# A change to a kernel

A Trainium2 kernel in raw Bass. Each change is traced through the code before it is run; then its result is given, and at the end why.

## The inputs

From the reference program:

~~~python
kernel_name = 'mk_perceiver_d2_seqx_r2_5acb4f'
~~~

The reference program's inputs, by name, type and shape:

~~~text
x: float32 [32, 32, 512]
ctx_1024: float32 [32, 257, 512]
L0_xattn_Wq: float32 [512, 512]
L0_xattn_bq: float32 [512]
L0_xattn_Wk: float32 [512, 512]
L0_xattn_bk: float32 [512]
L0_xattn_Wv: float32 [512, 512]
L0_xattn_bv: float32 [512]
L0_xattn_Wo: float32 [512, 512]
L0_xattn_bo: float32 [512]
L0_attn_Wq: float32 [512, 512]
L0_attn_Wk: float32 [512, 512]
L0_attn_Wv: float32 [512, 512]
L0_attn_gate_w: float32 [512, 512]
L0_attn_gate_b: float32 [512]
L0_attn_p_w: float32 [512, 512]
L0_attn_p_b: float32 [512]
L0_attn_out_w: float32 [512, 512]
L0_attn_out_b: float32 [512]
L0_attn_clock_w: float32 [512, 16]
L0_attn_clock_b: float32 [16]
L0_attn_ln1_g: float32 [512]
L0_attn_ln1_b: float32 [512]
L0_attn_ln2_g: float32 [512]
L0_attn_ln2_b: float32 [512]
L0_attn_mlp_w1: float32 [512, 2048]
L0_attn_mlp_b1: float32 [2048]
L0_attn_mlp_w2: float32 [2048, 512]
L0_attn_mlp_b2: float32 [512]
L0_ffn_Wg: float32 [512, 2048]
L0_ffn_bg: float32 [2048]
L0_ffn_Wu: float32 [512, 2048]
L0_ffn_bu: float32 [2048]
L0_ffn_Wd: float32 [2048, 512]
L0_ffn_bd: float32 [512]
L0_ffn_Wq: float32 [512, 512]
L0_ffn_keys: float32 [4, 64, 2, 64]
L0_ffn_down_embed: float32 [2048, 512]
L0_ffn_up_embed: float32 [2048, 512]
L1_xattn_ln_g: float32 [512]
L1_xattn_ln_b: float32 [512]
L1_xattn_Wq: float32 [512, 1024]
L1_xattn_Wkv: float32 [512, 2048]
L1_xattn_Wm: float32 [512, 1024]
L1_xattn_Wo: float32 [1024, 512]
L1_xattn_bo: float32 [512]
L1_attn_A: float32 [128]
L1_attn_Wb: float32 [512, 128]
L1_attn_bb: float32 [128]
L1_attn_Wc: float32 [128, 512]
L1_attn_bc: float32 [512]
L1_attn_Wd: float32 [512, 512]
L1_attn_bd: float32 [512]
L1_attn_Wdelta: float32 [512, 128]
L1_attn_bdelta: float32 [128]
L1_ffn_fast_b: float32 [16, 16]
L1_ffn_w_fc: float32 [2048, 512]
L1_ffn_w_proj: float32 [512, 2048]
L1_ffn_u: float32 [2048, 16]
L1_ffn_v: float32 [16, 512]
L1_ffn_gate: float32 []
~~~

## The kernel

This version passes the check below. Parts that the changes do not touch are left out, as marked.

~~~python
import numpy as np
import concourse.bass as bass
from concourse import mybir
from contextlib import ExitStack
B, L, D = 32, 32, 512
N = B * L
M = 257
KT_ = D // 128
TT = N // 128
C2 = N // 512
F = 2048
NQ = F // 512
TOPK = int(2 * np.log(L))
NKEYS, NEXP, PH = 64, 2048, 4
# ... lines 15 to 23 left out
def constant_tables():
    p = np.arange(128)
    tabs = {}
    tabs["ident"] = np.eye(128)
    l = np.arange(32)
    f = np.concatenate([np.arange(17), np.arange(1, 16)])
    ang = 2 * np.pi * np.outer(l, f) / 32
    base = np.where(np.arange(32)[None, :] < 17, np.cos(ang), np.sin(ang))
    tabs["dft"] = np.kron(np.eye(4), base)
# ... lines 33 to 39 stand in the diff
        rot[i + 1, i] = 1.0
    tabs["rot"] = rot.T
    fr = np.exp(-np.arange(16, dtype=np.float32) * np.float32(np.log(10000.0) / 16))
# ... lines 43 to 53 stand in the diff
    dc[0, ::32] = 32.0
    tabs["dc"] = dc
    ex = np.zeros((128, 512))
    for c in range(512):
        ex[c // 32, c] = 1.0
    tabs["expand"] = ex
    tabs["eps"] = np.full((128, 1), EPS)
    tabs["eps2"] = np.full((128, 1), EPS * EPS)
# ... lines 62 to 64 left out
TABLE_AT, at = {}, 0
# ... lines 66 to 74 left out
COLUMN_AT, at = {}, 0
# ... lines 76 to 79 left out
def perceiver(nc, dram, out):
# ... lines 81 to 86 left out
    with ctx:
        def sb(name, shape, dt=f32):
            return ctx.enter_context(nc.sbuf_tensor(name, shape, dt))
        def sem(name):
            return ctx.enter_context(nc.semaphore(name))
        consts = sb("consts", [128, TABLE_COLS])
        cols = sb("cols", [128, COLUMN_COLS])
        def tab(name, rows=128):
            a, n = TABLE_AT[name]
            return consts[0:rows, a:a + n]
        def col(name, i=0, rows=128):
            a = COLUMN_AT[name] + i
            return cols[0:rows, a:a + 1]
# ... lines 100 to 107 stand in the diff
                return until_last.enter_context(nc.sbuf_tensor(name, shape, f32))
            Y = shared("Y", [128, 4, N])
            XN = shared("XN", [128, 4, N])
            H = shared("H", [128, 2, 4, N])
            arena = shared("arena", [128, 6, 4, 512])
            RN = 17640
            R = shared("R", [128, RN])
# ... lines 115 to 146 left out
        def region(spec, base=R, limit=RN):
            got, at = {}, 0
            for name, shape in spec:
                n = int(np.prod(shape))
                ap = base[:, at:at + n]
                if len(shape) == 2:
                    ap = ap.rearrange("p (a b) -> p a b", a=shape[0])
                elif len(shape) == 3:
                    ap = ap.rearrange("p (a b c) -> p a b c", a=shape[0], b=shape[1])
                got[name] = ap
                at += n
            assert at <= limit, (at, limit)
            return got
        banks = [ctx.enter_context(nc.psum_tensor(f"bank{i}", [128, 512], f32)) for i in range(8)]
        act_bank_full, act_bank_free = sem("act_bank_full"), sem("act_bank_free")
        dve_bank_full, dve_bank_free = sem("dve_bank_full"), sem("dve_bank_free")
# ... lines 163 to 172 left out
        cx_ready, top_ready, topexp_ready = sem("cx_ready"), sem("top_ready"), sem("topexp_ready")
        w_ready, w_stored, m_loaded, mt_ready, m_zero = (sem("w_ready"), sem("w_stored"), sem("m_loaded"),
                                                         sem("mt_ready"), sem("m_zero"))
# ... lines 176 to 182 stand in the diff
            "d_xhi", "d_xlo", "d_phi", "d_plo", "d_kv",
            "e_a", "e_sp", "e_cum", "e_exp", "e_hh", "f_abs", "f_wp", "f_wf", "f_yhi",
            "f_ylo", "f_used", "f_hi", "f_q", "f_lo")}
# ... lines 186 to 193 left out
        UA, UV = Units(banks[0:4]), Units(banks[4:8])
        loads, slot_of, load_no, uses = [], {}, {}, [0] * 6
        turn = [0]
# ... lines 197 to 218 left out
        turn[0] = 0
# ... lines 220 to 249 left out
        turn[0] = 0
# ... lines 251 to 260 left out
        RA = region([("m", (TT, 128)), ("mt", (TT, 128)), ("qs", (2, 512)), ("C", (1, 8)), ("cx", (8, 4)),
                     ("st", (8, 6)), ("mv", (8, 2)), ("cr", (1, 32)), ("v8", (1, 8)), ("i8", (1, 8)), ("e8", (1, 8)),
                     ("fi8", (1, 8)),
                     ("eq", (6, 32)), ("w2", (2, 32)), ("bq", (1, 512)), ("bk", (1, 512))])
        xtm, ctm = XN[:, :, :].rearrange("p a b -> p (a b)").rearrange("p (t d) -> p t d", t=8), \
# ... lines 266 to 273 stand in the diff
                     ("t8", (PH, 8)), ("na", (2, PH, 8)), ("z", (1, 4)), ("rz", (1, 4)), ("ge", (PH, 8)), ("rs", (PH, 8)),
                     ("sd", (8, 64)), ("sel", (PH, 64))])
        RT = RC
        CWQ = XN[:, 2:4].rearrange("p a b -> p (a b)").rearrange("p (k n) -> p k n", k=4)
        hid_raw = R[:, 16384:16384 + 1024].rearrange("p (i n) -> p i n", i=2)
        SJ = [H[:, 0], H[:, 1], XN]
        R2 = R[:, 10304:14400]
        RD = region([("tail", (8, 128)), ("vtail", (1, 1024)), ("pt", (4, 512))], base=R2, limit=4096)
        RD["vt"] = Y[:, :, :]
        kts = [R[:, 5152 * i:5152 * i + 5152].rearrange("p (o i m) -> p o i m", o=8, i=2) for i in range(2)]
        RDm = region([("m256", (8, 32)), ("c256", (4, 32))], base=R[:, 14400:15592], limit=1192)
        RDa = region([("p", (4, 612)), ("kv", (2, 8, 64))], base=arena[:, 2:4, :, :].rearrange("p s a b -> p (s a b)"), limit=4096)
        XNf = XN[:, :, :].rearrange("p a b -> p (a b)")
        RDx = region([("o", (8, CT)), ("q", (2, 8, 64)), ("ptail", (1, 512)), ("aot", (2, 256))], base=XNf, limit=4096)
        OUT1 = RDx["o"]
        LND = dict(sq=R2.rearrange("p (c n) -> p c n", c=2),
# ... lines 290 to 298 stand in the diff
            keys = kts[bb // 2 % 2].rearrange("p o i m -> p o (i m)")
            return keys[:, :, 289 * (bb % 2):289 * (bb % 2) + 289]
# ... lines 301 to 304 left out
        RE = region([("dl", (1, N)), ("bb", (1, N)), ("z", (2, N)), ("t", (2, N)), ("reset", (1, N)), ("hh", (1, N)),
# ... lines 306 to 327 left out
        def ch(c):
            return slice(512 * c, 512 * c + 512)
        def cs(cc):
            return slice(CT * cc, CT * cc + CT)
        def tl(t):
            return slice(128 * t, 128 * t + 128)
        block = ctx.enter_context(nc.Block())
        @block.tensor
        def _(pe):
            stage = [0]
            mm = nc.tensor.matmul
# ... lines 339 to 342 left out
            def open_act(key):
                u = UA.new(key)
                if u >= 4:
                    pe.wait_ge(act_bank_free, u - 3)
                return UA.banks[u % 4]
            def open_dve(key):
                u = UV.new(key)
                if u >= 4:
                    pe.wait_ge(dve_bank_free, u - 3)
                return UV.banks[u % 4]
            def on_act(key):
                pe.wait_ge(act_bank_free, UA.at[key] + 1)
            def on_dve(key):
                pe.wait_ge(dve_bank_free, UV.at[key] + 1)
# ... lines 357 to 418 left out
            for o in range(4):
                for c in range(C2):
                    b = open_act(("av", o, c))
                    linear(b[:, :], W("av"), tl(o), LQ, ch(c)).then_inc(act_bank_full, 1)
# ... lines 423 to 433 left out
            for c in range(C2):
                normed(pe, 0, c)
                b = open_act(("clock", c))
                for k in range(4):
                    last = mm(b[0:16, :], RB["cw"][:, k, :], XN[:, k, ch(c)], start=(k == 0), stop=(k == 3))
                last.then_inc(act_bank_full, 1)
            for w in ("bq", "bk", "bg", "bp"):
                weight(w)
            def project(o, names):
                for w in names:
# ... lines 444 to 491 stand in the diff
                for k in range(4):
# ... lines 493 to 510 stand in the diff
                    linear(b[:, :], W("bo"), tl(o), RB["ot"], ch(c)).then_inc(dve_bank_full, 1)
            free_after_dve("bo")
# ... lines 513 to 650 left out
                        last = nc.tensor.transpose(b[:, tl(g)], probs(bb, g, 128 * blk, 128), tab("ident"))
# ... lines 652 to 657 left out
            def weighted(bb):
# ... lines 659 to 661 left out
                def part(lhs, rhs, first, row, stop):
                    for g in range(4):
                        for c in range(4):
                            a = 128 * (4 * (g // 2) + c) + 64 * (g % 2)
                            last = mm(b[32 * c:32 * c + 32, 64 * g:64 * g + 64], lhs[:, 128 * g + 32 * c:128 * g + 32 * c + 32],
                                      rhs[:, a:a + 64], start=(first and g == 0), stop=stop, tile_position=(row, 32 * c),
                                      skip_group_check=True)
# ... lines 669 to 831 left out
            def step(ins):
                ins.then_inc(step_sem, 1)
                steps[0] += 1
                eng.wait_ge(step_sem, steps[0])
# ... lines 836 to 839 left out
        def _(act):
            end_stage, step = common(act, act_step)
            fn = nc.scalar.activation
            def unit(key):
                u = UA.at[key]
                act.wait_ge(act_bank_full, u + 1)
                return UA.banks[u % 4]
            def copy_out(dst, src):
                fn(dst, src, ACT.Copy).then_inc(act_bank_free, 1)
# ... lines 849 to 890 left out
            fn(RA["e8"][0:32, 0, 0:TOPK], RA["v8"][0:32, 0, 0:TOPK], ACT.Exp, bias=small[0:32, 8:9],
               accum_out=small[0:32, 9:10]).then_inc(topexp_ready, 1)
# ... lines 893 to 895 left out
            for o in range(4):
                for c in range(C2):
                    b = unit(("av", o, c))
                    fn(LK[:, o, ch(c)], b[:, :], ACT.Identity, bias=col("L0_xattn_bv", o)).then_inc(act_bank_free, 1)
            end_stage()
            layernorm(0)
            for c in range(C2):
                b = unit(("clock", c))
                fn(RB["ck"][0:16, 0, ch(c)], b[0:16, :], ACT.Identity, bias=col("clock_b", 0, 16)).then_inc(act_bank_free, 1)
            act.wait_ge(act_bank_free, UA.at[("clock", C2 - 1)] + 1)
            def log1pexp(z, t, done):
                step(fn(t, z, ACT.Abs))
                step(fn(t, t, ACT.Exp, scale=-1.0))
                fn(t, t, ACT.Ln, bias=tab("one")[0:z.shape[0], :]).then_inc(done, 1)
            log1pexp(RB["ck"][0:16, 0, :], RB["t"][0:16, 0, :], S["b_ckln"])
            def gates_in(o):
                for w, dst, bias in (("bg", gate_buf, "L0_attn_gate_b"), ("bp", p_buf, "L0_attn_p_b")):
# ... lines 913 to 950 stand in the diff
                split_high(n)
                if n < C2:
                    normed(act, 1, n)
                    fn(xn_high[:, :, ch(n)], XN[:, :, ch(n)], ACT.Copy).then_inc(S["x_high"], 1)
            for j in range(NQ):
                for o in range(4):
                    for c in range(C2):
                        n = 8 * j + 2 * o + c
                        b = unit(("b1", j, o, c))
                        if n >= 2:
                            act.wait_ge(S["h_low"], n - 1)
                        fn(hid_raw[:, n % 2], b[:, :], ACT.Gelu, bias=col("L0_attn_mlp_b1", 4 * j + o)).then_inc(act_bank_free, 1)
                        act.wait_ge(act_bank_free, UA.at[("b1", j, o, c)] + 1)
                        fn(hid_high[:, o, ch(c)], hid_raw[:, n % 2], ACT.Copy).then_inc(S["h_high"], 1)
# ... lines 965 to 972 left out
            for c in range(C2):
                fn(y_high[:, :, ch(c)], Y[:, :, ch(c)], ACT.Copy).then_inc(S["x_high"], 1)
            for t in range(TT):
                copy_out(RC["sim"][:, t, :], unit(("sim", t))[:, :])
            def hidden_high(u):
                j, o, c = u // 8, u // 2 % 4, u % 2
                vrow(("cu", j, o, c))
                fn(hid_high[:, o, ch(c)], RC["s"][:, u % 4, :], ACT.Copy).then_inc(S["h_high"], 1)
            for j in range(NQ):
                for o in range(4):
                    for c in range(C2):
                        u = 8 * j + 2 * o + c
                        b = unit(("cg", j, o, c))
                        if u >= 4:
                            act.wait_ge(S["h_low"], 32 + u - 3)
                        fn(RC["s"][:, u % 4, :], b[:, :], ACT.Silu, bias=col("L0_ffn_bg", 4 * j + o)
                           ).then_inc(act_bank_free, 1)
                        if 2 * o + c:
                            hidden_high(u - 1)
                    if o % 2 == 0:
                        act.wait_ge(S["c_topin"], 2 * j + o // 2 + 1)
                        fn(RT["rep"], RT["rep"], ACT.Exp)
                        fn(RT["sd"], RT["sd"], ACT.Exp).then_inc(S["c_topexp"], 1)
# ... lines 996 to 998 left out
                hidden_high(8 * j + 7)
                split_high(piece_no[(("cg", j), 3)] + PIECES)
# ... lines 1001 to 1014 stand in the diff
                if pr:
                    act.wait_ge(act_bank_full, UA.at[("mem", pr - 1, OT1 - 1)] + 1)
                fn(cth[:, :, :, :], ct if pr else ct_first, ACT.Copy).then_inc(S["d_chi"], 1)
# ... lines 1018 to 1022 left out
            def d_piece_high(n):
                if n < 4 * len(GROUPS):
# ... lines 1025 to 1028 left out
                    fn(dp_high[:, n % 4], W(name)[:, :, tl(n % 4)], ACT.Copy).then_inc(S["d_phi"], 1)
            def exponentials(bb):
                for g in range(4):
# ... lines 1032 to 1034 left out
                    if bb >= 2:
                        act.wait_ge(dve_bank_full, UV.at[("ptail", bb // 2 - 1)] + 1)
                    else:
                        act.wait_ge(S["d_zero"], 2)
                    fn(RDa["p"][:, g, 320 * (bb % 2):320 * (bb % 2) + 289], b[:, 0:289], ACT.Exp, bias=small[:, 16 + x:17 + x], scale=HD1 ** -0.5,
                       accum_out=small[:, 24 + x:25 + x]).then_inc(act_bank_free, 1)
# ... lines 1041 to 1157 left out
        def _(dve):
            end_stage, step = common(dve, dve_step)
            v = nc.vector
            def unit(key):
                u = UV.at[key]
                dve.wait_ge(dve_bank_full, u + 1)
                return UV.banks[u % 4]
            def on_act(key):
                dve.wait_ge(act_bank_free, UA.at[key] + 1)
            def stored(key):
                dve.wait_ge(dve_bank_free, UV.at[key] + 1)
# ... lines 1169 to 1184 left out
            def add_to_stream(key, o, c, bias=None):
                b = unit(key)
                x = XT[:, o, ch(c)]
                if bias is None:
                    v.tensor_tensor(x, b[:, :], x, ALU.add).then_inc(dve_bank_free, 1)
                else:
                    v.scalar_tensor_tensor(x, b[:, :], bias, x, ALU.add, ALU.add).then_inc(dve_bank_free, 1)
            def split_low(n):
                if n < len(pieces):
                    name, o = pieces[n]
                    dve.wait_ge(S["w_high"], n + 1)
                    v.tensor_tensor(piece_low[:, n % PIECES], W(name)[:, :, tl(o)], piece_high[:, n % PIECES].bitcast(f32),
                                    ALU.subtract).then_inc(S["w_low"], 1)
            def down(name, bias, j):
                for c in range(C2):
                    for o in range(4):
                        add_to_stream((name, j, c, o), o, c, col(bias, o) if j == 0 else None)
# ... lines 1202 to 1209 stand in the diff
            step(last)
            for t in range(TT):
# ... lines 1212 to 1214 left out
            step(v.reciprocal(small[:, 0:8], small[:, 0:8]))
# ... lines 1216 to 1218 left out
            for t in range(TT):
                b = unit(("ldq", t))
                v.tensor_copy(LQ[:, :, tl(t)], b[:, :].rearrange("p (k n) -> p k n", k=4)).then_inc(dve_bank_free, 1)
            for t in range(TT):
                on_act(("qf", t))
                b = unit(("kf", t))
                v.tensor_tensor_reduce(out=RA["qs"][:, t % 2, :], in0=RA["qs"][:, t % 2, :], in1=b[:, :], scale=1.0, scalar=0.0,
                                       op0=ALU.mult, op1=ALU.add, accum_out=RA["C"][:, 0, t:t + 1]).then_inc(dve_bank_free, 1)
            dve.wait_ge(dve_bank_free, UV.at[("kf", TT - 1)] + 1)
            dve.wait_ge(in_consts, 32)
            v.tensor_tensor(RA["cx"], RA["C"][:, 0, :].unsqueeze(2).to_broadcast([128, 8, 4]),
                            tab("own_batch").unsqueeze(1).to_broadcast([128, 8, 4]), ALU.mult).then_inc(cx_ready, 1)
            b = unit("corr")
            cr, v8, i8, e8, fi8 = (RA[n][0:32, 0, :] for n in ("cr", "v8", "i8", "e8", "fi8"))
            v.tensor_copy(cr, b[0:32, 0:32]).then_inc(dve_bank_free, 1)
            dve.wait_ge(dve_bank_free, UV.at["corr"] + 1)
# ... lines 1235 to 1237 left out
            v.tensor_scalar(small[0:32, 8:9], v8[:, 0:1], -1.0, None, ALU.mult).then_inc(top_ready, 1)
# ... lines 1239 to 1241 left out
            eq = RA["eq"][0:32, :, :]
# ... lines 1243 to 1251 left out
                for c in range(C2):
                    add_to_stream(("ao", o, c), o, c, col("L0_xattn_bo", o))
# ... lines 1254 to 1259 stand in the diff
            for c in range(C2):
                v.scalar_tensor_tensor(RB["ck"][0:16, 0, ch(c)], RB["ck"][0:16, 0, ch(c)], 0.0, RB["t"][0:16, 0, ch(c)],
                                       ALU.max, ALU.add).then_inc(S["b_clock"], 1)
# ... lines 1263 to 1277 stand in the diff
                step(v.tensor_tensor_scan(t1, reset[:, 0, :], t0, 0.0, ALU.mult, ALU.subtract))
                v.tensor_scalar(t1, t1, -60.0, 50.0, ALU.max, ALU.min).then_inc(S["b_gcs"], 1)
                on_act(("bp", o, C2 - 1))
                pv3 = p.rearrange("p (b l) -> p b l", **byb)
# ... lines 1282 to 1315 stand in the diff
                    v.scalar_tensor_tensor(Y[:, o, ch(c)], b[:, :], col("L0_attn_out_b", o), Y[:, o, ch(c)], ALU.add, ALU.add
                                           ).then_inc(dve_bank_free, 1)
# ... lines 1318 to 1326 left out
            for j in range(NQ):
                for o in range(4):
                    for c in range(C2):
                        n = 8 * j + 2 * o + c
                        dve.wait_ge(S["h_high"], n + 1)
                        v.tensor_tensor(hid_low[:, o, ch(c)], hid_raw[:, n % 2], hid_high[:, o, ch(c)].bitcast(f32), ALU.subtract
                                        ).then_inc(S["h_low"], 1)
# ... lines 1334 to 1341 left out
            def route(t):
# ... lines 1343 to 1386 left out
                step(v.tensor_tensor(RC["Tx"][:, t].rearrange("p h x -> p (h x)"), e[:, 0:128], e[:, 128:256], ALU.add))
# ... lines 1388 to 1397 left out
                v.tensor_copy(RC["Ey"][:, t], RT["sd"][:, 4:8, :])
                v.tensor_tensor(RC["Ex"][:, t], RT["sd"][:, 0:4, 0:32], rz.to_broadcast([128, PH, 32]), ALU.mult
                                ).then_inc(S["c_fac"], 1)
            def hidden_low(u):
                j, o, c = u // 8, u // 2 % 4, u % 2
                dve.wait_ge(S["h_high"], 32 + u + 1)
                v.tensor_tensor(hid_low[:, o, ch(c)], RC["s"][:, u % 4, :], hid_high[:, o, ch(c)].bitcast(f32), ALU.subtract
                                ).then_inc(S["h_low"], 1)
            for j in range(NQ):
                for o in range(4):
                    for c in range(C2):
# ... lines 1409 to 1411 left out
                        v.scalar_tensor_tensor(RC["s"][:, u % 4, :], b[:, :], col("L0_ffn_bu", 4 * j + o), RC["s"][:, u % 4, :],
                                               ALU.add, ALU.mult).then_inc(dve_bank_free, 1)
# ... lines 1414 to 1419 left out
                        split_low(piece_no[(("cu", j), o)] + PIECES)
                hidden_low(8 * j + 7)
# ... lines 1422 to 1444 stand in the diff
                if n >= 2:
                    dve.wait_ge(dve_bank_full, UV.at[("pt", (n - 2) // TT, (n - 2) % TT)] + 1)
                last = v.tensor_tensor(pj, flat[:, 0:512], flat[:, 512:1024], ALU.add)
                if j == NQ - 1:
                    step(last)
                    last = v.tensor_tensor(pj[:, 511:512], pj[:, 511:512], RC["xv"][:, 0, t:t + 1], ALU.add)
                last.then_inc(S["c_p"], 1)
            def weigh(j, t):
# ... lines 1453 to 1455 left out
                v.tensor_tensor(x, b[:, :].rearrange("p (e n) -> p e n", e=4), x, ALU.mult).then_inc(dve_bank_free, 1)
# ... lines 1457 to 1561 left out
            reset = RE["reset"]
# ... lines 1563 to 1570 left out
            dl, bbar, cum, tt = RE["dl"][:, 0, :], RE["bb"][:, 0, :], RE["z"][:, 1, :], RE["t"][:, 1, :]
# ... lines 1572 to 1654 left out
        def _(pool):
# ... lines 1656 to 1660 left out
            for o in range(4):
                for i, w in enumerate(("bq", "bk")):
                    pool.wait_ge(act_bank_free, UA.at[(w, o, C2 - 1)] + 1)
                    pool.wait_ge(dve_bank_full, UV.at[("r" + w, o, C2 - 1)] + 1)
                    x3 = H[:, 0, i, :].rearrange("p (b l) -> p b l", l=L)
                    g.tensor_tensor(x3, x3, tab("cos").unsqueeze(1).to_broadcast([128, B, L]), ALU.mult).then_inc(S["b_cos"], 1)
# ... lines 1667 to 1669 left out
            for t in range(TT):
                i = t % 2
                tf = RT["tf"][:, i]
                pool.wait_ge(S["c_fac"], t + 1)
# ... lines 1674 to 1683 left out
                step(g.tensor_tensor(eqf[:, 0:1024], eqf[:, 0:1024], eqf[:, 1024:2048], ALU.add))
                step(g.tensor_tensor(eqf[:, 0:512], eqf[:, 0:512], eqf[:, 512:1024], ALU.add))
                step(g.tensor_tensor(RC["Ry"][:, t].rearrange("p h x -> p (h x)"), eqf[:, 0:256], eqf[:, 256:512], ALU.add))
                g.tensor_scalar(RC["Ry"][:, t], RC["Ry"][:, t], -1.0, 8.0, ALU.mult, ALU.add).then_inc(S["c_dense"], 1)
            pool.wait_ge(dve_bank_full, UV.at[("cu", NQ - 1, 3, C2 - 1)] + 1)
# ... lines 1689 to 1711 stand in the diff
            g.memset(RDa["p"], 0.0).then_inc(S["d_zero"], 1)
            pool.wait_ge(S["d_zero"], 2)
            pool.wait_ge(act_bank_free, UA.at["m256"] + 1)
            for pr in range(PAIRS):
# ... lines 1716 to 1718 left out
                elif pr >= 2:
                    pool.wait_ge(act_bank_full, UA.at[("sc", 2 * (pr - 2) + 1, 3)] + 1)
                if pr:
                    pool.wait_ge(dve_bank_full, UV.at[("vtail", pr - 1, 1)] + 1)
# ... lines 1723 to 1870 left out
    columns = np.zeros((128, COLUMN_COLS), np.float32)
# ... lines 1872 to 1910 left out
~~~

## The check

Each version is built for the chip and then run in the instruction-level simulator with its race detector on. The run must end, and the outputs must be finite and agree with the reference within bounds. A version can fail by a data race, a semaphore race, a deadlock, NaN or inf, wrong values, a read of memory that it has not written, or a refusal by the build. The simulator fills memory that was never written with NaN and refuses most reads of bytes that still belong to an earlier tile. The race detector takes semaphore waits and drains, with what follows from them, as order. Queue order serves between TensorE's matmuls and transposes, except in the row-tile case below; on another engine it does not order a compute instruction's write after an earlier compute instruction's read, whatever the distance. It also counts as data races, when nothing orders them, two engines on one PSUM bank and 32-partition quadrant, reads included; two matmuls from different row tiles of one tiling mode into one bank and quadrant; and two Pool instructions in which different Q7 cores both read or both write the same 16 partitions, the cores being counted from each operand's start partition. A wait on an engine's compute instruction covers its earlier compute instructions. Most reads of SBUF or PSUM bytes last written under another tensor's name are refused, padding included.

## Change 1, to the kernel above

~~~diff
--- before.py
+++ after.py
@@ -33,7 +33,8 @@
     wf = np.where((f == 0) | (f == 16), 1.0, 2.0)
     tabs["corr"] = np.tile((base * wf[None, :]).T / (32 * 512), (4, 1))
     tabs["own_batch"] = (p[:, None] // 32 == np.arange(4)[None, :]) * 1.0
-    tabs["head_ones"] = np.kron(np.eye(4), np.ones((32, 32)))
+    tabs["head_sum"] = (p[:, None] // 32 == np.arange(32)[None, :]) * 1.0
+    tabs["head_spread"] = (p[:, None] % 32 == p[None, :] // 32) * 1.0
     rot = np.zeros((128, 128))
     for i in range(0, 128, 2):
         rot[i, i + 1] = -1.0
@@ -43,11 +44,9 @@
     th = (np.arange(32, dtype=np.float32)[None, :] * fr[:, None]).astype(np.float32)
     tabs["cos"] = np.cos(th)[(p % 32) // 2]
     tabs["sin"] = np.sin(th)[(p % 32) // 2]
-    ok = (p[:, None] // 32 == p[None, :] // 32) & (p[:, None] <= p[None, :])
-    tabs["causal"] = np.where(ok, 0.0, -2.0 ** 99)
+    tabs["causal"] = np.where(p[:, None] % 32 <= np.arange(32)[None, :], 0.0, -2.0 ** 99)
     tabs["mean_ones"] = np.full((128, 128), 1.0 / D)
     tabs["hid_ones"] = np.full((128, 128), 1.0 / F)
-    tabs["ones"] = np.ones((128, 32))
     tabs["iota"] = np.tile(np.arange(64.0), (128, 1))
     tabs["rank"] = np.tile(8.0 - np.arange(8.0), (128, 1))
     dc = np.zeros((128, 128))
@@ -100,8 +99,6 @@
         XT = sb("XT", [128, 4, N])
         small = sb("small", [128, 64])
         f32r = mybir.dt.float32r
-        ident_r = sb("ident_r", [128, 128], f32r)
-        causal_r = sb("causal_r", [128, 128], f32r)
         PIECES = 8
         with ExitStack() as until_last:
             def shared(name, shape):
@@ -176,7 +173,7 @@
         ln_sq, ln_out, ln_gain = sem("ln_sq"), sem("ln_out"), sem("ln_gain")
         out_stored = sem("out_stored")
         S = {n: sem(n) for n in (
-            "b_ckln", "b_clock", "b_gsp", "b_gcs", "b_gcp", "b_pdif", "b_pexp", "b_sq", "b_qk", "b_cos",
+            "b_ckln", "b_clock", "b_gsp", "b_gcs", "b_gcp", "b_pdif", "b_pexp", "b_sq", "b_rn", "b_cos",
             "c_topin", "c_topexp", "c_p", "c_kb", "c_fac", "c_dense", "c_ee", "c_mul", "c_y", "c_wq",
             "w_high", "w_low", "x_high", "x_low", "h_high", "h_low",
             "d_self", "d_zero", "d_max", "d_ct", "d_chi", "d_clo", "d_whi", "d_wlo", "d_ct256",
@@ -266,8 +263,8 @@
             Y[:, :, :].rearrange("p a b -> p (a b)").rearrange("p (t d) -> p t d", t=8)
         LQ, LK = H[:, 0], H[:, 1]
         RL = region([("sq", (2, 2048)), ("r1", (2, 512)), ("r2", (2, 512))])
-        RB = region([("v", (8, 512)), ("ot", (4, N)), ("reset", (1, N)), ("ck", (1, N)), ("p", (8, 512)), ("p2", (1, N)),
-                     ("cw", (4, 16)), ("t", (2, N)), ("pm", (1, 32)), ("den", (1, 128))])
+        RB = region([("v", (8, 16, 33)), ("ot", (4, N)), ("reset", (1, N)), ("ck", (1, N)), ("p", (4, 256)), ("p2", (1, N)),
+                     ("out", (8, 128)), ("rg", (1, N)), ("cw", (4, 16)), ("t", (2, N)), ("pm", (1, 32))])
         RC = region([("sim", (8, 512)), ("kb", (4, 128)), ("Tx", (8, PH, 32)), ("Ex", (8, PH, 32)), ("Ry", (8, PH, 64)),
                      ("Ey", (8, PH, 64)), ("eq", (1, 2048)), ("s", (4, 512)), ("xv", (1, 8)),
                      ("pj", (2, 512)), ("tv", (8, 8)), ("ti", (8, 8)), ("tf", (2, 8, 8)), ("cand", (PH, 64)), ("rep", (PH, 64)),
@@ -290,9 +287,9 @@
                    r2=R[:, 5152 + 4096:5152 + 5120].rearrange("p (c n) -> p c n", c=2))
         stage_out = [R[:, 5152:5152 + 4096].rearrange("p (b o t) -> p b o t", b=PAIRS, o=4),
                      XNf.rearrange("p (b o t) -> p b o t", b=PAIRS, o=4)]
+        norms = H[:, 0, 2, 0:512]
         gate_buf, p_buf = [H[:, 1, 0, :], H[:, 1, 3, :]], [H[:, 1, 1, :], RB["p2"][:, 0, :]]
         EE = RC["sim"].rearrange("p t n -> p (t n)").rearrange("p (i n) -> p i n", i=2)
-        TR = RC["s"].rearrange("p i n -> p (i n)").rearrange("p (i n) -> p i n", i=2)
         ct = H[:, 0, 0:2, :].rearrange("p k (b m) -> p (k b m)", b=2).rearrange("p (k b m) -> p k b m", k=4, b=2)
         ct_first = arena[:, 3, :, :].rearrange("p k (b m) -> p k b m", b=2)
         def batch_keys(bb):
@@ -444,48 +441,78 @@
                     for c in range(C2):
                         b = open_act((w, o, c))
                         linear(b[:, :], W(w), tl(o), XN, ch(c)).then_inc(act_bank_full, 1)
-            def clock_norms_rotations(o):
-                for c in range(C2):
-                    pe.wait_ge(S["b_clock"], C2)
+            def clocks(o):
+                pe.wait_ge(S["b_clock"], C2)
+                for c in range(C2):
                     b = open_dve(("ck", o, c))
                     mm(b[:, :], tab("expand", 16)[:, tl(o)], RB["ck"][0:16, 0, ch(c)], start=True, stop=True
                        ).then_inc(dve_bank_full, 1)
+            def rotations(o):
                 for i, w in enumerate(("bq", "bk")):
                     for c in range(C2):
                         on_act((w, o, c))
                         b = open_dve(("r" + w, o, c))
                         mm(b[:, :], tab("rot"), H[:, 0, i, ch(c)], start=True, stop=True).then_inc(dve_bank_full, 1)
-                for i, w in enumerate(("bq", "bk")):
+            def norm_sums(o):
+                pe.wait_ge(S["b_sq"], 4 * (o + 1))
+                b = open_act(("n", o))
+                for i in range(2):
                     for c in range(C2):
-                        pe.wait_ge(S["b_sq"], 4 * o + 2 * i + c + 1)
-                        b = open_act(("n" + w, o, c))
-                        mm(b[:, :], tab("head_ones"), H[:, 0, 2 + i, ch(c)], start=True, stop=True).then_inc(act_bank_full, 1)
+                        j = 32 * (2 * i + c)
+                        last = mm(b[j:j + 32, :], tab("head_sum"), H[:, 0, 2 + i, ch(c)], start=True, stop=True,
+                                  tile_position=(0, j))
+                last.then_inc(act_bank_full, 1)
+            def norm_spread(o):
+                pe.wait_ge(S["b_rn"], o + 1)
+                for c in range(C2):
+                    for i in range(2):
+                        j = 32 * (2 * i + c)
+                        b = open_dve(("n", o, i, c))
+                        mm(b[:, :], tab("head_spread")[j:j + 32, :], norms[j:j + 32, :], start=True, stop=True,
+                           tile_position=(j, 0)).then_inc(dve_bank_full, 1)
             def scores(o):
-                pe.wait_ge(S["b_qk"], 2 * (o + 1))
-                for hf in range(2):
+                heads = [open_act(("s", o, h)) for h in range(4)]
+                for i in range(4):
                     for h in range(4):
                         hp = slice(32 * h, 32 * h + 32)
-                        b = open_act(("s", o, hf, h))
-                        mm(b[:, :].rearrange("p (t n) -> p t n", t=4), ident_r[:, :],
-                           causal_r[:, :].unsqueeze(1).to_broadcast([128, 4, 128]), start=True, stop=False)
-                        for t in range(4):
-                            tt = tl(4 * hf + t)
-                            last = mm(b[:, tl(t)], H[hp, 0, 1, tt], H[hp, 0, 0, tt], start=False, stop=(t == 3),
-                                      tile_position=(32 * h, 0))
-                        last.then_inc(act_bank_full, 1)
+                        mm(heads[h][32 * i:32 * i + 32, 0:256].rearrange("p (x n) -> p x n", x=TT), tab("ident")[hp, hp],
+                           tab("causal")[hp, :].unsqueeze(1).to_broadcast([32, TT, 32]), start=True, stop=False,
+                           tile_position=(32 * h, 32 * i), skip_group_check=True)
+                for tt in range(TT):
+                    if tt % 4 == 0:
+                        on_dve(("n", o, 1, tt // 4))
+                    for i in range(4):
+                        tok = slice(128 * tt + 32 * i, 128 * tt + 32 * i + 32)
+                        for h in range(4):
+                            hp = slice(32 * h, 32 * h + 32)
+                            last = mm(heads[h][32 * i:32 * i + 32, 32 * tt:32 * tt + 32], H[hp, 0, 1, tok], H[hp, 0, 0, tok],
+                                      start=False, stop=(tt == TT - 1), tile_position=(32 * h, 32 * i), skip_group_check=True)
+                            if tt == TT - 1 and i == 3:
+                                last.then_inc(act_bank_full, 1)
             def values(o):
-                for tt in range(TT):
-                    on_act(("s", o, tt // 4, 3))
-                    b = open_dve(("pv", o, tt))
-                    for h in range(4):
-                        hp = slice(32 * h, 32 * h + 32)
-                        pt_ = RB["p"][:, 4 * (tt // 4) + h, tl(tt % 4)]
-                        mm(b[hp, 0:128], RB["v"][:, tt, 128 * o + 32 * h:128 * o + 32 * h + 32], pt_,
-                           start=True, stop=True, tile_position=(0, 32 * h))
-                        last = mm(b[hp, 128:256], tab("ones"), pt_, start=True, stop=True, tile_position=(0, 32 * h))
+                for u in range(4):
+                    on_act(("s", o, 3))
+                    b = open_dve(("pv", o, u))
+                    for t in range(2):
+                        tt = 2 * u + t
+                        for h in range(4):
+                            for i in range(4):
+                                r = slice(32 * i, 32 * i + 32)
+                                last = mm(b[r, 33 * (4 * t + h):33 * (4 * t + h) + 33], RB["p"][r, h, 32 * tt:32 * tt + 32],
+                                          RB["v"][r, tt, 4 * o + h, :], start=True, stop=True, tile_position=(32 * i, 32 * i))
                     last.then_inc(dve_bank_full, 1)
-            project(0, ("bg", "bp", "bq", "bk"))
-            clock_norms_rotations(0)
+            def turn(o):
+                on_dve(("pv", o, 3))
+                for hf in range(2):
+                    b = open_act(("turn", o, hf))
+                    for t in range(4):
+                        last = nc.tensor.transpose(b[:, tl(t)], RB["out"][:, 4 * hf + t, :], tab("ident"))
+                    last.then_inc(act_bank_full, 1)
+            project(0, ("bg", "bp"))
+            clocks(0)
+            project(0, ("bq", "bk"))
+            rotations(0)
+            norm_sums(0)
             weight("bv")
             for t in range(TT):
                 b = open_act(("v", t))
@@ -493,18 +520,26 @@
                     last = mm(b[:, :], XN[:, k, tl(t)], W("bv")[:, k, :], start=(k == 0), stop=(k == 3))
                 last.then_inc(act_bank_full, 1)
             free_after_act("bv")
+            norm_spread(0)
             for o in range(4):
                 if o < 3:
                     project(o + 1, ("bg", "bp"))
+                    clocks(o + 1)
                 scores(o)
+                if o:
+                    turn(o - 1)
                 if o < 3:
                     project(o + 1, ("bq", "bk"))
-                    clock_norms_rotations(o + 1)
+                    rotations(o + 1)
+                    norm_sums(o + 1)
                 values(o)
+                if o < 3:
+                    norm_spread(o + 1)
             for w in ("bq", "bk", "bg", "bp"):
                 free_after_act(w)
-            on_dve(("pv", 3, TT - 1))
+            turn(3)
             weight("bo")
+            on_act(("turn", 3, 1))
             for o in range(4):
                 for c in range(C2):
                     b = open_dve(("bo", o, c))
@@ -913,38 +948,44 @@
                     for c in range(C2):
                         b = unit((w, o, c))
                         fn(dst[o % 2][:, ch(c)], b[:, :], ACT.Identity, bias=col(bias, o)).then_inc(act_bank_free, 1)
-            def factors(o):
                 act.wait_ge(act_bank_free, UA.at[("bg", o, C2 - 1)] + 1)
                 if o == 0:
                     act.wait_ge(S["b_clock"], C2)
                 log1pexp(gate_buf[o % 2], RB["t"][:, 0, :], S["b_gsp"])
+            def gates_exp(o):
+                act.wait_ge(S["b_gcs"], o + 1)
+                fn(gate_buf[o % 2], RB["t"][:, 1, :], ACT.Exp).then_inc(S["b_gcp"], 1)
+                act.wait_ge(S["b_pdif"], o + 1)
+                fn(p_buf[o % 2], p_buf[o % 2], ACT.Exp).then_inc(S["b_pexp"], 1)
+            def queries_keys(o):
                 for i, w in enumerate(("bq", "bk")):
                     for c in range(C2):
                         b = unit((w, o, c))
                         fn(H[:, 0, 2 + i, ch(c)], b[:, :], ACT.Square).then_inc(S["b_sq"], 1)
                         copy_out(H[:, 0, i, ch(c)], b[:, :])
-                act.wait_ge(S["b_gcs"], o + 1)
-                fn(gate_buf[o % 2], RB["t"][:, 1, :], ACT.Exp).then_inc(S["b_gcp"], 1)
-                act.wait_ge(S["b_pdif"], o + 1)
-                fn(p_buf[o % 2], p_buf[o % 2], ACT.Exp).then_inc(S["b_pexp"], 1)
-                for i, w in enumerate(("bq", "bk")):
-                    for c in range(C2):
-                        b = unit(("n" + w, o, c))
-                        fn(H[:, 0, 2 + i, ch(c)], b[:, :], ACT.Sqrt).then_inc(act_bank_free, 1)
+                fn(norms, unit(("n", o))[:, :], ACT.Sqrt).then_inc(act_bank_free, 1)
+            def turned(o):
+                for hf in range(2):
+                    copy_out(RB["ot"][:, o, ch(hf)], unit(("turn", o, hf))[:, :])
             gates_in(0)
-            factors(0)
+            gates_exp(0)
+            queries_keys(0)
             for t in range(TT):
                 b = unit(("v", t))
-                copy_out(RB["v"][:, t, :], b[:, :])
+                copy_out(RB["v"][:, t, :, 0:32], b[:, :].rearrange("p (h n) -> p h n", n=32))
             for o in range(4):
                 if o < 3:
                     gates_in(o + 1)
-                for hf in range(2):
-                    for h in range(4):
-                        b = unit(("s", o, hf, h))
-                        fn(RB["p"][:, 4 * hf + h, :], b[:, :], ACT.Exp, scale=32 ** -0.5).then_inc(act_bank_free, 1)
+                for h in range(4):
+                    b = unit(("s", o, h))
+                    fn(RB["p"][:, h, :], b[:, 0:256], ACT.Exp, scale=32 ** -0.5).then_inc(act_bank_free, 1)
                 if o < 3:
-                    factors(o + 1)
+                    gates_exp(o + 1)
+                if o:
+                    turned(o - 1)
+                if o < 3:
+                    queries_keys(o + 1)
+            turned(3)
             end_stage()
             layernorm(1)
             for n in range(PIECES):
@@ -1001,14 +1042,33 @@
                 split_high(piece_no[(("cu", j), 3)] + PIECES)
                 for o in range(4):
                     split_high(piece_no[(("cd", j), o)] + PIECES)
-            for j in range(NQ):
-                if j == 0:
-                    act.wait_ge(dve_bank_full, UV.at[("cd", 3, C2 - 1, 3)] + 1)
-                if j >= 3:
-                    act.wait_ge(dve_bank_full, UV.at[("cf", j - 3, TT - 1)] + 1)
-                for t in range(TT):
-                    b = unit(("ce", j, t))
-                    fn(SJ[j % 3][:, t % 4, ch(t // 4)], b[:, :], ACT.Silu).then_inc(act_bank_free, 1)
+            def products(n):
+                j, t = n // TT, n % TT
+                if n >= 2:
+                    act.wait_ge(S["c_mul"], n - 1)
+                for h in range(PH):
+                    for x in range(8):
+                        a = 512 * h + 64 * x
+                        last = fn(EE[:, n % 2, a:a + 64], RC["Ey"][:, t, h, :], ACT.Copy,
+                                  scale=RC["Ex"][:, t, h, 8 * j + x:8 * j + x + 1])
+                last.then_inc(S["c_ee"], 1)
+            def hidden(j, t):
+                b = unit(("ce", j, t))
+                fn(SJ[j % 3][:, t % 4, ch(t // 4)], b[:, :], ACT.Silu).then_inc(act_bank_free, 1)
+            act.wait_ge(S["c_fac"], TT)
+            products(0)
+            products(1)
+            act.wait_ge(dve_bank_full, UV.at[("cd", 3, C2 - 1, 3)] + 1)
+            for t in range(TT):
+                hidden(0, t)
+            for n in range(TT * NQ):
+                j, t = n // TT + 1, n % TT
+                if j < NQ:
+                    if j >= 3 and t == 0:
+                        act.wait_ge(dve_bank_full, UV.at[("cf", j - 3, TT - 1)] + 1)
+                    hidden(j, t)
+                if n + 2 < TT * NQ:
+                    products(n + 2)
             end_stage()
             def split_high(pr):
                 act.wait_ge(S["d_ct"], 32 * (pr + 1))
@@ -1202,8 +1262,6 @@
                         if c == C2 - 1:
                             split_low(piece_no[((name, j), o)] + PIECES)
             dve.wait_ge(in_consts, 32)
-            v.tensor_copy(ident_r[:, :], tab("ident"))
-            v.tensor_copy(causal_r[:, :], tab("causal"))
             dve.wait_ge(in_xtm, 16)
             for t in range(TT):
                 last = v.bn_stats(RA["st"][:, t, :], xtm[:, t, :])
@@ -1254,6 +1312,7 @@
             end_stage()
             layernorm(0)
             reset = RB["reset"]
+            v.memset(RB["v"][:, :, :, 32:33], 1.0)
             step(v.memset(reset, 1.0))
             step(v.memset(reset[:, 0, :].rearrange("p (b l) -> p b l", l=L)[:, :, 0:1], 0.0))
             dve.wait_ge(S["b_ckln"], 1)
@@ -1263,15 +1322,8 @@
             pcs, q, k = H[:, 1, 2, :], H[:, 0, 0, :], H[:, 0, 1, :]
             t0, t1 = RB["t"][:, 0, :], RB["t"][:, 1, :]
             byb = dict(l=L)
-            def normalise(o):
-                for t in range(TT):
-                    b = unit(("pv", o, t))
-                    if t or o:
-                        stored(("pv", o, t - 1) if t else ("pv", o - 1, TT - 1))
-                    step(v.reciprocal(RB["den"][:, 0, :], b[:, 128:256]))
-                    v.tensor_tensor(RB["ot"][:, o, tl(t)], b[:, 0:128], RB["den"][:, 0, :], ALU.mult
-                                    ).then_inc(dve_bank_free, 1)
-            for o in range(4):
+            rg = RB["rg"][:, 0, :]
+            def gates(o):
                 g, p = gate_buf[o % 2], p_buf[o % 2]
                 dve.wait_ge(S["b_gsp"], o + 1)
                 step(v.scalar_tensor_tensor(t0, g, 0.0, t0, ALU.max, ALU.add))
@@ -1282,34 +1334,57 @@
                 step(v.tensor_reduce(RB["pm"][:, 0, :], pv3, AX.X, ALU.max))
                 v.tensor_tensor(pv3, pv3, RB["pm"][:, 0, :].unsqueeze(2).to_broadcast([128, B, L]), ALU.subtract
                                 ).then_inc(S["b_pdif"], 1)
+                dve.wait_ge(S["b_gcp"], o + 1)
+                step(v.tensor_scalar(rg, g, 1e-8, None, ALU.add))
+                step(v.reciprocal(rg, rg))
                 dve.wait_ge(S["b_pexp"], o + 1)
                 for c in range(C2):
                     b = unit(("ck", o, c))
                     v.tensor_tensor(p[:, ch(c)], b[:, :], p[:, ch(c)], ALU.mult).then_inc(dve_bank_free, 1)
-                dve.wait_ge(dve_bank_free, UV.at[("ck", o, C2 - 1)] + 1)
-                v.tensor_tensor_scan(pcs, reset[:, 0, :], p, 0.0, ALU.mult, ALU.add)
+                stored(("ck", o, C2 - 1))
+                step(v.tensor_tensor_scan(pcs, reset[:, 0, :], p, 0.0, ALU.mult, ALU.add))
+                step(v.tensor_scalar(pcs, pcs, 1e-8, None, ALU.add))
+                step(v.reciprocal(pcs, pcs))
+                v.tensor_tensor(pcs, g, pcs, ALU.mult)
+                step(v.tensor_tensor(p, p, rg, ALU.mult))
+            def rotate(o):
                 for w, t_ in (("bq", t0), ("bk", t1)):
                     for c in range(C2):
                         b = unit(("r" + w, o, c))
                         v.tensor_tensor(t_[:, ch(c)].rearrange("p (b l) -> p b l", **byb),
                                         b[:, :].rearrange("p (b l) -> p b l", **byb),
                                         tab("sin").unsqueeze(1).to_broadcast([128, 16, L]), ALU.mult).then_inc(dve_bank_free, 1)
-                on_act(("nbk", o, C2 - 1))
-                nrm = H[:, 0, 2:4, :]
-                step(v.tensor_scalar(nrm, nrm, 1e-12, None, ALU.max))
-                v.scalar_tensor_tensor(H[:, 0, 3, :], g, 1e-8, H[:, 0, 3, :], ALU.add, ALU.mult)
-                step(v.scalar_tensor_tensor(H[:, 0, 2, :], pcs, 1e-8, H[:, 0, 2, :], ALU.add, ALU.mult))
-                if o:
-                    normalise(o - 1)
-                step(v.reciprocal(nrm, nrm))
-                v.tensor_tensor(pcs, g, H[:, 0, 2, :], ALU.mult)
-                v.tensor_tensor(p, p, H[:, 0, 3, :], ALU.mult)
+                stored(("rbk", o, C2 - 1))
                 dve.wait_ge(S["b_cos"], 2 * (o + 1))
                 v.tensor_tensor(q, q, t0, ALU.add)
                 step(v.tensor_tensor(k, k, t1, ALU.add))
-                v.tensor_tensor(q, q, pcs, ALU.mult).then_inc(S["b_qk"], 1)
-                v.tensor_tensor(k, k, p, ALU.mult).then_inc(S["b_qk"], 1)
-            normalise(3)
+                v.tensor_tensor(q, q, pcs, ALU.mult)
+                step(v.tensor_tensor(k, k, p_buf[o % 2], ALU.mult))
+            def norm(o):
+                on_act(("n", o))
+                step(v.tensor_scalar(norms, norms, 1e-12, None, ALU.max))
+                v.reciprocal(norms, norms).then_inc(S["b_rn"], 1)
+                for c in range(C2):
+                    for i, x in enumerate((q, k)):
+                        b = unit(("n", o, i, c))
+                        v.tensor_tensor(x[:, ch(c)], b[:, :], x[:, ch(c)], ALU.mult).then_inc(dve_bank_free, 1)
+            def normalise(o):
+                for u in range(4):
+                    b = unit(("pv", o, u))[:, 0:264].rearrange("p (x n) -> p x n", n=33)
+                    den = small[:, 48 + 8 * (u % 2):56 + 8 * (u % 2)]
+                    step(v.reciprocal(den, b[:, :, 32]))
+                    v.tensor_tensor(RB["out"][:, 2 * u:2 * u + 2, :].rearrange("p t (h n) -> p (t h) n", n=32), b[:, :, 0:32],
+                                    den.unsqueeze(2).to_broadcast([128, 8, 32]), ALU.mult).then_inc(dve_bank_free, 1)
+            gates(0)
+            rotate(0)
+            norm(0)
+            for o in range(4):
+                if o < 3:
+                    gates(o + 1)
+                    rotate(o + 1)
+                normalise(o)
+                if o < 3:
+                    norm(o + 1)
             for o in range(4):
                 for c in range(C2):
                     b = unit(("bo", o, c))
@@ -1422,23 +1497,18 @@
                 split_low(piece_no[(("cg", j), 3)] + PIECES)
                 split_low(piece_no[(("cu", j), 3)] + PIECES)
                 down("cd", "L0_ffn_bd", j)
-            tmp = RC["eq"][:, 0, :].rearrange("p (h x y) -> p h x y", h=PH, x=8)
+            flat = RC["eq"][:, 0, :]
+            tmp = flat.rearrange("p (h x y) -> p h x y", h=PH, x=8)
             dve.wait_ge(S["c_dense"], TT)
             def spread(j, t):
                 n = TT * j + t
                 xs = slice(8 * j, 8 * j + 8)
                 if n:
                     dve.wait_ge(S["c_p"], n)
-                for h in range(PH // 2):
-                    T = RC["Tx"][:, t, h, xs].unsqueeze(2).to_broadcast([128, 8, 64])
-                    Ry = RC["Ry"][:, t, h, :].unsqueeze(1).to_broadcast([128, 8, 64])
-                    last = v.tensor_tensor(tmp[:, h], T, Ry, ALU.is_gt)
-                step(last)
-                flat = RC["eq"][:, 0, :]
+                step(v.tensor_tensor(tmp, RC["Tx"][:, t, :, xs].unsqueeze(3).to_broadcast([128, PH, 8, 64]),
+                                     RC["Ry"][:, t].unsqueeze(2).to_broadcast([128, PH, 8, 64]), ALU.is_gt))
                 dve.wait_ge(S["c_ee"], n + 1)
-                v.tensor_tensor(flat[:, 0:1024], flat[:, 0:1024], EE[:, n % 2, 0:1024], ALU.mult)
-                v.scalar_tensor_tensor(flat[:, 1024:2048], TR[:, n % 2, :], 0.0, EE[:, n % 2, 1024:2048], ALU.is_gt, ALU.mult
-                                       ).then_inc(S["c_mul"], 1)
+                v.tensor_tensor(flat, flat, EE[:, n % 2, :], ALU.mult).then_inc(S["c_mul"], 1)
                 dve.wait_ge(S["c_mul"], n + 1)
                 step(v.tensor_tensor(flat[:, 0:1024], flat[:, 0:1024], flat[:, 1024:2048], ALU.add))
                 pj = RC["pj"][:, t % 2, :]
@@ -1689,23 +1759,6 @@
             for c in range(C2):
                 g.tensor_tensor(Y[:, :, ch(c)], y_high[:, :, ch(c)].bitcast(f32), y_low[:, :, ch(c)].bitcast(f32), ALU.add
                                 ).then_inc(S["c_y"], 1)
-            pool.wait_ge(S["c_fac"], TT)
-            pool.wait_ge(S["c_dense"], TT)
-            pool.wait_ge(S["h_low"], 2 * 8 * NQ)
-            for n in range(TT * NQ):
-                j, t = n // TT, n % TT
-                if n >= 2:
-                    pool.wait_ge(S["c_mul"], n - 1)
-                for h in range(PH):
-                    Ex = RC["Ex"][:, t, h, 8 * j:8 * j + 8].unsqueeze(2).to_broadcast([128, 8, 64])
-                    Ey = RC["Ey"][:, t, h, :].unsqueeze(1).to_broadcast([128, 8, 64])
-                    last = g.tensor_tensor(EE[:, n % 2, 512 * h:512 * h + 512].rearrange("p (x y) -> p x y", x=8), Ex, Ey, ALU.mult)
-                for h in range(PH // 2, PH):
-                    T = RC["Tx"][:, t, h, 8 * j:8 * j + 8].unsqueeze(2).to_broadcast([128, 8, 64])
-                    Ry = RC["Ry"][:, t, h, :].unsqueeze(1).to_broadcast([128, 8, 64])
-                    a = 512 * (h - PH // 2)
-                    last = g.tensor_tensor(TR[:, n % 2, a:a + 512].rearrange("p (x y) -> p x y", x=8), T, Ry, ALU.subtract)
-                last.then_inc(S["c_ee"], 1)
             end_stage()
             pool.wait_ge(act_bank_full, UA.at[("dq", 1, 3, C2 - 1)] + 1)
             g.memset(RD["tail"], 0.0).then_inc(S["d_zero"], 1)
~~~

### Trace

**1. Inventory, in diff order.**
- Tables: `head_ones`, `ones` go; `head_sum` (32 columns) and `head_spread` (128) come; `causal` becomes 32 columns wide. `ident_r` and `causal_r` go.
- Semaphore `b_qk` becomes `b_rn`. `RB` is laid out anew; `norms` is a view of `H`; `TR` goes.
- PE: `clocks`, `rotations`, `norm_sums`, `norm_spread`, `scores`, `values`, `turn`, in a new order.
- ACT: `gates_in`, `gates_exp`, `queries_keys`, `turned`; in the later stage `products` interleaved with `hidden`.
- DVE: memset of the `v` ones column; `gates`, `rotate`, `norm`, `normalise`; one 4-head `is_gt` in `spread`.
- Pool: the `EE`/`TR` loop goes.

**2. Space and tables.** `RB`: 4224 + 4096 + 1024 + 1024 + 1024 + 1024 + 1024 + 1024 + 64 + 2048 + 32 = 16608, under `RN = 17640`. The tables shrink by 96 columns. `cw` now starts at 14464; `RA` and `RL` both end below 6200, so an early load of it meets neither.

**3. Norm sums.** `head_sum` has K=128, M=32; the four outputs start at partitions 0, 32, 64, 96 of one bank, all from the full-height row position. Rows j..j+3 hold head sums, the other 28 are zero. Does Sqrt read unwritten PSUM? No: four quadrants of 32 fill all 128 rows. Zero rows become 1e-12, then 1e12, and `head_spread` multiplies them by 0: finite.

**4. Norm spread.** Row tiles 0, 64, 32, 96 write four successive UV banks, one each. The Trainium skill's PSUM page warns of different row tiles in one bank and quadrant; `open_dve` waits for DVE's free before a bank is taken again, so none meet.

**5. Scores.** Row tile h writes only `heads[h]`. The causal matmul with `start=True` clears bank h, quadrant i, and writes columns 0:256; the eight later ones add inside those columns. The last start for a quadrant precedes every add to it. Values: `ident[hp, hp]` copies the 32-row mask, key ≤ query. q and k are complete by `on_dve(("n", o, 1, tt // 4))`, since the UV order is (i=0,c), (i=1,c).

**6. Values and turn.** Row tile i writes quadrant i only; slots 33·(4t+h) end at 264, inside 512. Column 32 is the sum, from the ones column. `RB["out"]` is overwritten by `normalise(o+1)` only after `pv(o+1)` is full, and PE issues `turn(o)` before `values(o+1)`. `RB["p"]` is rewritten after `s(o+1)`, which follows `values(o)` on PE.

**7. Unit order.** UV on PE: ck0, r0, n0, ck1, r1, pv0, n1, ck2. DVE: `gates(0)`, `rotate(0)`, `norm(0)`, `gates(1)`, `rotate(1)`, `normalise(0)`, `norm(1)`: the same. UA on PE: bg, bp, bq, bk, n, v×8, bg, bp, s×4, (turn), bq, bk, n. ACT consumes the same.

**8. Does the attention loop lock?** At o=1 PE issues `project(2)`, `clocks(2)`, `scores(1)`. ACT's `gates_exp(2)` needs DVE `gates(2)`, after `norm(1)`, whose bank inputs PE issued in `norm_spread(1)`. `turn(0)` needs pv0 freed, before `norm(1)`. `values(1)` opens banks held by r2, which `rotate(2)` frees before its `b_cos` wait. o=3 drops the projections and ends in `turn(3)`, `on_act(("turn", 3, 1))`. No cycle.

**9. `gates_in(o+1)` now runs log1pexp before `scores(o)`. Does it overwrite `t0` while `rotate(o)` reads it?** ACT first waits for bg(o+1); PE issues that after `norm_spread(o)`, which waits `b_rn >= o+1`; DVE raises it after `step(... k, p_buf ...)`. Closed by `b_rn`. The same chain covers `p_buf` and `gate_buf`.

**10. `norms` reuse.** Square(o+1) into `H[:, 0, 2]` waits for bq(o+1), issued after `norm_spread(o)`. Sqrt(o) waits for the sums that read the squares. Raw q/k copies for o+1 likewise follow `scores(o)`. Pool's cosine keeps its two waits.

**11. DVE neighbours.** `pcs = g*pcs` has no step, but the following `step` on `p` covers it; `q += t0` is covered by the step on k; `t1` is rewritten after `b_gcp`. `den` alternates, and the step on u+1 covers the read at u. Algebra: q·g/(pcs+1e-8)/|q| and k·p/(g+1e-8)/|k|, as before.

**12. The memset of `v[..., 32:33]` reaches 0..4224 of `R`, over `RL` `sq` and the first 128 columns of `r1`. Can layernorm(0) still be reading these?** The layernorm bodies are left out. The rows of `r1` touched belong to chunk 0, and the memset follows DVE's whole layernorm; whether another reader is outstanding cannot be read from the printed lines. `step(v.memset(reset, 1.0))` then completes it, long before PE reads `v`; ACT writes only 0:32.

**13. Products.** The removed Pool waits ahead of the loop were `c_fac`, `c_dense`, `h_low`. `EE` lies over `sim`; ACT waits `c_fac >= 8`, after DVE's routing. `c_dense` is still waited for by DVE before it reads `Ry`; `h_low` guarded `s`, no longer written. `products(n)` waits `c_mul >= n-1`, so the multiply of n-2 is done. `512*h + 64*x` matches `(h x y)`. The per-partition `scale` of shape [128,1] is what ScalarE takes as a pointer operand. `is_gt` has three free dims, the 3-D form of tensor_tensor.

**14. Does the interleaving lock?** `products(n+2)` needs DVE's spread n, which from n=2 needs `pt` of n-2 from PE. `hidden(j,t)` runs 8 ahead, so data arrive in time. Should PE issue all eight `ce(1,·)` before `pt(0,0)`, ACT would stop at `products(4)` with `ce(1,3)` unread, and `ce(1,7)` would find no bank. PE's order there is left out; with `ce(j+1,t)` alternating with `pt(j,t)`, which ACT's loop mirrors, it runs on. At n=16, `hidden(3,0)` waits `cf(0,7)`, whose spreads are long released.

**15. Weighing.** Printed lines close the attention rewrite. The riskiest new access there is ACT's early write to `t0`, closed by `pe.wait_ge(S["b_rn"], o + 1)`. Two open spots hang on unseen lines: a lock in the products loop, then a race on the memset. The forecast is a pass, with moderate doubt.

Verdict before the run: it passes the check (chance of passing: 69 in 100).

### Result

The version passed the check.

## Why change 1 passed

A near version failed with a data race:

~~~text
PsumBankConflict: PSUM bank conflict (core 0): PE WRITE(bank1) and the earlier PE WRITE(bank1) both use PSUM bank 1, partitions 0-31, and nothing orders them: the earlier instruction is PE instruction #363 and engine PE is only synchronized with PE instructions through #347. PSUM collision: two Tensor Engine matmuls from different row tiles (stationary operands at SBUF partitions 0 and 32, tiling mode 32x32) write the same PSUM bank quadrant (partitions 0-31 and 0-31) without ordering. The PE array runs different row tiles of one tiling mode concurrently; on trn2 this is NRT error 1004 (PSUM_COLLISION) at 4 or more fp32 columns per matmul and silently wrong sums at 1-2 columns.
[cut]
~~~

From that version to this one (the hunks that bear on the fault; 5 others are left out):

~~~diff
--- before.py
+++ after.py
@@ -474,21 +472,25 @@
                            tile_position=(j, 0)).then_inc(dve_bank_full, 1)
             def scores(o):
-                for hf in range(2):
-                    b = open_act(("s", o, hf))
-                    mm(b[:, :].rearrange("p (x n) -> p x n", x=16), ident_r[:, :],
-                       causal_r[:, :].unsqueeze(1).to_broadcast([128, 16, 32]), start=True, stop=False)
-                    on_dve(("n", o, 1, hf))
-                    for t in range(4):
+                heads = [open_act(("s", o, h)) for h in range(4)]
+                for i in range(4):
+                    for h in range(4):
+                        hp = slice(32 * h, 32 * h + 32)
+                        mm(heads[h][32 * i:32 * i + 32, 0:256].rearrange("p (x n) -> p x n", x=TT), tab("ident")[hp, hp],
+                           tab("causal")[hp, :].unsqueeze(1).to_broadcast([32, TT, 32]), start=True, stop=False,
+                           tile_position=(32 * h, 32 * i), skip_group_check=True)
+                for tt in range(TT):
+                    if tt % 4 == 0:
+                        on_dve(("n", o, 1, tt // 4))
+                    for i in range(4):
+                        tok = slice(128 * tt + 32 * i, 128 * tt + 32 * i + 32)
                         for h in range(4):
                             hp = slice(32 * h, 32 * h + 32)
-                            for i in range(4):
-                                tok = slice(128 * (4 * hf + t) + 32 * i, 128 * (4 * hf + t) + 32 * i + 32)
-                                a = 128 * t + 32 * h
-                                last = mm(b[32 * i:32 * i + 32, a:a + 32], H[hp, 0, 1, tok], H[hp, 0, 0, tok], start=False,
-                                          stop=(t == 3 and h == 3), tile_position=(32 * h, 32 * i), skip_group_check=True)
-                    last.then_inc(act_bank_full, 1)
+                            last = mm(heads[h][32 * i:32 * i + 32, 32 * tt:32 * tt + 32], H[hp, 0, 1, tok], H[hp, 0, 0, tok],
+                                      start=False, stop=(tt == TT - 1), tile_position=(32 * h, 32 * i), skip_group_check=True)
+                            if tt == TT - 1 and i == 3:
+                                last.then_inc(act_bank_full, 1)
             def values(o):
                 for u in range(4):
-                    on_act(("s", o, u // 2))
+                    on_act(("s", o, 3))
                     b = open_dve(("pv", o, u))
                     for t in range(2):
~~~

The easiest place to break is `scores`, where heads sit on different row groups: `hp = slice(32 * h, 32 * h + 32)` with `tile_position=(32 * h, 32 * i)`. The rule, stated by the task's check, the message and the Trainium skill's PSUM page, is that two matmuls from different row tiles of one tiling mode may not write one bank and 32-partition quadrant unordered. Queue order on TensorE does not serve across row tiles.

The near version opened one bank per half, `b = open_act(("s", o, hf))`, and every head wrote `b[32 * i:32 * i + 32, a:a + 32]`. Its columns differed by head, but bank and quadrant i did not. The message names bank1, partitions 0-31, stationary partitions 0 and 32, mode 32x32. That fits heads 0 and 1 at i = 0, likely the pair, since the message prints no source line.

This version keeps them apart with `heads = [open_act(("s", o, h)) for h in range(4)]`. Row tile h writes only `heads[h]`, its causal `start=True` matmul included. Each bank therefore sees one row tile until ACT's `Exp` frees it.

`values` does put four row tiles in one bank, but `tile_position=(32 * i, 32 * i)` gives each its own quadrant. `norm_spread` gives each row tile a separate bank.

On a chip. No chip run of this version is shown, and a pass in the simulator leaves that open.

The trace in hindsight. Step 5 decided it: "Row tile h writes only `heads[h]`", which is exactly what the near version lacked; steps 4 and 6 close the same hazard in `norm_spread` and `values`. On step 14: `spread` raises `c_mul` for n before it waits for `pt` of n-2, so by the waits in `spread` alone `products(n+2)` needs only `pt` of n-3, through `c_p`. In step 14's hypothetical order those waits alone would stop ACT at `products(5)` with `ce(1,4)` unread, and `ce(1,7)` would still find a bank. Recounted: `RB` 16608, tables down by 96 columns, 264 of 512 columns in `values`, `hidden(3,0)` at n = 16.

Steps 12 and 14 rested on left-out lines: the layernorm bodies, and PE's order of `ce` and `pt`. The pass settles both in the simulator: no race was reported on the ones-column memset, and the products loop did not lock. Step 14's supposed locking order (eight `ce(1,·)` before `pt(0,0)`) stays a hypothetical, not run; the printed waits alone do not make it lock, and where DVE calls `weigh` is left out.

To carry over. When small matmuls are packed with `tile_position`, list for each PSUM bank and 32-partition quadrant which row tiles write it while it is open. Separate columns do not keep two row tiles apart; separate banks or quadrants do.
